# A change to a kernel

A Trainium2 kernel in Tile for eight cores. Each change is traced through the code before it is run; then its result is given, and at the end why.

## The inputs

From the reference program:

~~~python
kernel_name = 'mk_recurrent_d2_jaxref_r8_a2907b'
~~~

The reference program's inputs, by name, type and shape, before any split over the cores:

~~~text
L0_attn_inputs: bfloat16 [16, 512, 128]
L0_attn_Wq: bfloat16 [128, 128]
L0_attn_bq: bfloat16 [128]
L0_ffn_phi_w: bfloat16 [2048, 128]
L0_ffn_phi_b: bfloat16 [2048]
L0_ffn_expert_w: bfloat16 [64, 128, 128]
L0_ffn_expert_b: bfloat16 [64, 128]
L1_attn_W_in: bfloat16 [128, 128]
L1_attn_W_ig: bfloat16 [128, 128]
L1_attn_b_ig: bfloat16 [128]
L1_attn_W_rg: bfloat16 [128, 128]
L1_attn_b_rg: bfloat16 [128]
L1_attn_lam: bfloat16 [128]
L1_attn_W_out: bfloat16 [128, 128]
L1_attn_h0: bfloat16 [1, 1, 128]
L1_attn_norm_w: bfloat16 [128]
L1_ffn_W_r: bfloat16 [128, 128]
L1_ffn_W_k: bfloat16 [128, 128]
L1_ffn_W_v: bfloat16 [128, 128]
L1_ffn_mu_r: bfloat16 [128]
L1_ffn_mu_k: bfloat16 [128]
~~~

## The kernel

This version passes the check below.

~~~python
import numpy as np
import ml_dtypes
from concourse import mybir, bass
from concourse.libnrt import PhysicalAddress, get_dma_mask_from_physical, logical_to_physical_core_id
AF = mybir.ActivationFunctionType
ALU = mybir.AluOpType
AX = mybir.AxisListType
F32 = mybir.dt.float32
BF = mybir.dt.bfloat16
I32 = mybir.dt.int32
ENG = mybir.EngineType
SQD = float(1.0 / np.sqrt(np.float32(128.0)))
def input_shard_spec():
    ax = ("core_a", "core_b", "hbm")
    return {
        "L0_attn_inputs": (ax, None, None),
        "L0_ffn_expert_w": (ax, None, None),
        "L0_ffn_expert_b": (ax, None),
    }
def _table():
    k = np.arange(128)
    ident = np.eye(128)
    zd = (k[:, None] % 4 == np.arange(4)[None, :]).astype(np.float32)
    zc = (k[:, None] // 4 == np.arange(32)[None, :]).astype(np.float32)
    cent = np.eye(128) - 1.0 / 128
    avg = np.full((128, 128), 1.0 / 128)
    ones = np.ones((128, 128))
    sel = np.zeros((128, 256))
    for i in range(2):
        for m in range(128):
            sel[4 * i + m % 4, 128 * i + m] = 1.0
    return np.concatenate([ident, zd, zc, ones, cent, avg, sel], axis=1).astype(ml_dtypes.bfloat16)
def kernel(tc, ins, outs):
    nc = tc.nc
    V, S, G, T = nc.vector, nc.scalar, nc.gpsimd, nc.tensor
    out = outs[0]
    groups = [list(range(8))]
    table = nc.inline_tensor(_table(), name="ctab")
    with (
        tc.sbuf_pool(name="sb", bufs=1) as sb,
        tc.sbuf_pool(name="wk", bufs=2) as wk,
        tc.psum_pool(name="pl", bufs=2) as pl,
        tc.psum_pool(name="pt", bufs=2) as pt,
        tc.psum_pool(name="pz", bufs=2) as pz,
        tc.psum_pool(name="px", bufs=2) as px,
    ):
        with tc.manual_schedule(engines={ENG.PE, ENG.DVE, ENG.Activation, ENG.Pool}):
            wrm = sb.tile([128, 256], BF, name="wrm")
            G.memset(wrm[:], 0.0)
            xt = sb.tile([128, 8, 128], BF, name="xt")
            xv = ins["L0_attn_inputs"].rearrange("b (p t) d -> p b (t d)", t=4)
            ph = sb.tile([128, 16, 128], BF, name="ph")
            phv = ins["L0_ffn_phi_w"].rearrange("(j p) d -> p j d", p=128)
            ct = sb.tile([128, 804], BF, name="ct")
            for b, eng in enumerate((nc.sync, S)):
                eng.dma_start(out=xt[:, 4 * b:4 * b + 4, :].rearrange("p t d -> p (t d)"), in_=xv[:, b, :])
            for g in range(2):
                S.dma_start(out=ph[:, 4 * g:4 * g + 4, :], in_=phv[:, 4 * g:4 * g + 4, :])
            S.preload_act_table_set("natural_log_exp_and_others")
            nc.sync.dma_start(out=ct[:, 0:292], in_=table[:, 0:292])
            pbr = sb.tile([16, 128], BF, name="pbr")
            nc.sync.dma_start(out=pbr[:], in_=ins["L0_ffn_phi_b"].rearrange("(j p) -> j p", j=16))
            for g in range(2, 4):
                nc.sync.dma_start(out=ph[:, 4 * g:4 * g + 4, :], in_=phv[:, 4 * g:4 * g + 4, :])
            vec = sb.tile([5, 128], BF, name="vec")
            names = ("L0_attn_bq", "L1_attn_b_ig", "L1_attn_b_rg", "L1_attn_lam", "L1_attn_h0", "L1_attn_norm_w", "L1_ffn_mu_r", "L1_ffn_mu_k")
            def load_row(i, tile, row):
                src = ins[names[i]]
                src = src[0] if names[i] == "L1_attn_h0" else src[:].unsqueeze(0)
                nc.sync.dma_start(out=tile[row:row + 1, :], in_=src)
            vec3 = sb.tile([3, 128], BF, name="vec3")
            for i in range(3):
                load_row(5 + i, vec3, i)
            wst = sb.tile([128, 7, 128], BF, name="wst")
            for i, nm in enumerate(("L1_attn_W_in", "L1_attn_W_ig", "L1_attn_W_rg", "L1_attn_W_out", "L1_ffn_W_r", "L1_ffn_W_k", "L1_ffn_W_v")):
                nc.sync.dma_start(out=wst[:, i, :], in_=ins[nm][:, :])
            for i in range(5):
                load_row(i, vec, i)
            wq = sb.tile([128, 128], BF, name="wq")
            nc.sync.dma_start(out=wq[:], in_=ins["L0_attn_Wq"][:, :])
            nc.sync.dma_start(out=ct[:, 292:804], in_=table[:, 292:804])
            ew = sb.tile([128, 8, 128], BF, name="ew")
            nc.sync.dma_start(out=ew[:], in_=ins["L0_ffn_expert_w"].rearrange("n d h -> d n h"))
            eb = sb.tile([8, 128], BF, name="eb")
            nc.sync.dma_start(out=eb[:], in_=ins["L0_ffn_expert_b"][:, :])
            pbrow = sb.tile([1, 2048], BF, name="pbrow")
            nc.sync.dma_start(out=pbrow[:], in_=ins["L0_ffn_phi_b"][:].unsqueeze(0))
            ident = ct[:, 0:128]
            zdm = ct[:, 128:132]
            zcm = ct[:, 132:164]
            ones = ct[:, 164:292]
            cent = ct[:, 292:420]
            avg = ct[:, 420:548]
            sel = ct[0:8, 548:804]
            eps5 = sb.tile([128, 1], F32, name="eps5")
            G.memset(eps5[:], 1e-5)
            eps6 = sb.tile([128, 1], F32, name="eps6")
            G.memset(eps6[:], 1e-6)
            eps16 = sb.tile([128, 1], F32, name="eps16")
            G.memset(eps16[:], 16e-6)
            onep = sb.tile([128, 1], F32, name="onep")
            G.memset(onep[:], 1.0 + 1e-6)
            eps8 = sb.tile([128, 1], F32, name="eps8")
            G.memset(eps8[:], 1e-8)
            mhalf = sb.tile([128, 8], F32, name="mhalf")
            G.memset(mhalf[:], -0.5)
            identf = sb.tile([128, 128], F32, name="identf")
            ttm = sb.tile([128, 2, 516], BF, name="ttm")
            G.memset(ttm[:], 0.0)
            VV = sb.tile([128, 8, 128], BF, name="VV")
            xTs = []
            for b in range(2):
                xT = sb.tile([128, 4, 130], BF, name=f"xT{b}")
                G.memset(xT[:, :, 0:2], 0.0)
                xTs.append(xT)
            xn = sb.tile([128, 8, 128], BF, name="xn")
            mv = sb.tile([128, 8, 2], F32, name="mv")
            rstd = sb.tile([128, 8], F32, name="rstd")
            lnv = sb.tile([128, 8], F32, name="lnv")
            xnT = sb.tile([128, 1024], BF, name="xnT")
            phB = sb.tile([128, 16, 128], BF, name="phB")
            pbT = sb.tile([128, 16], F32, name="pbT")
            st0 = sb.tile([128, 8, 6], F32, name="st0")
            pbp = sb.tile([16, 32, 4], BF, name="pbp")
            wp = pl.tile([128, 256], F32, tag="l", name="wp")
            def warm(n):
                for i in range(n):
                    T.matmul(wp[:], wrm[:, 0:128], wrm[:], start=True, stop=True)
            warm(14)
            def stats(ts):
                for t in ts:
                    V.bn_stats(st0[:, t, :], xt[:, t, :])
                for t in ts:
                    V.bn_aggr(mv[:, t, :], st0[:, t, :])
            def norm(b):
                sl = slice(4 * b, 4 * b + 4)
                S.activation(lnv[:, sl], mv[:, sl, 1], AF.Ln, bias=eps5[:])
                S.activation(rstd[:, sl], lnv[:, sl], AF.Exp, scale=-0.5)
            def xnorm(b):
                for t in (4 * b + 3, 4 * b, 4 * b + 1, 4 * b + 2):
                    eng = G if t == 7 else V
                    eng.tensor_scalar(xn[:, t, :], xt[:, t, :], mv[:, t, 0:1], rstd[:, t:t + 1], ALU.subtract, ALU.mult)
            def xturn(b):
                tp = px.tile([128, 512], BF, tag="x")
                for t in range(4):
                    T.transpose(tp[:, 128 * t:128 * t + 128], xn[:, 4 * b + t, :], ident)
                V.tensor_copy(xnT[:, 512 * b:512 * b + 512], tp[:])
            def phiturn(g, eng):
                tp = pt.tile([128, 4, 128], BF, tag="t")
                for j in range(4):
                    T.transpose(tp[:, j, :], ph[:, 4 * g + j, :], ident)
                o, i_ = phB[:, 4 * g:4 * g + 4, :].rearrange("d j (p l) -> d j l p", l=4), tp[:].rearrange("d j (l p) -> d j l p", l=4)
                if eng is S:
                    S.copy(o, i_)
                else:
                    V.tensor_copy(o, i_)
            fs = sb.tile([128, 5], F32, name="fs")
            fa = sb.tile([128, 1], F32, name="fa")
            fm = sb.tile([1, 1], F32, name="fm")
            fi = sb.tile([1, 1], I32, name="fi")
            stats(range(0, 4))
            norm(0)
            phiturn(0, S)
            warm(4)
            stats(range(4, 6))
            xnorm(0)
            stats(range(6, 8))
            xturn(0)
            norm(1)
            G.tensor_copy(pbp[:], pbr[:].rearrange("j (l p) -> j p l", l=4))
            bp = pz.tile([128, 16], BF, tag="z")
            T.transpose(bp[:], pbp[:].rearrange("j p l -> j (p l)"), ident[0:16, 0:16])
            S.copy(pbT[:], bp[:])
            xnorm(1)
        EB = sb.tile([128, 16, 1024], BF, name="EB")
        XS = sb.tile([128, 8, 256], BF, name="XS")
        XR = sb.tile([128, 8, 256], BF, name="XR")
        YA = sb.tile([128, 8, 256], BF, name="YA")
        OG = [[sb.tile([128, 8, 256], BF, name=f"OG{b}{h}") for h in range(2)] for b in range(2)]
        with tc.collective(replica_groups=groups, shared_outs=[XR[:], YA[:], OG[0][0][:], OG[0][1][:], OG[1][0][:], OG[1][1][:]], sems=6) as cc:
            dds = {}
            xps_ = {}
            def logits(j, hs=(0, 1)):
                for h in hs:
                    lp = pl.tile([128, 512], F32, tag="l")
                    T.matmul(lp[:], phB[:, j, :], xnT[:, 512 * h:512 * h + 512], start=True, stop=True)
                    S.activation(EB[:, j, 512 * h:512 * h + 512], lp[:], AF.Exp, bias=pbT[:, j:j + 1])
            def turn(j, n=8, zs=(0,)):
                dds.setdefault(j, [])
                for z0 in zs:
                    tp = pt.tile([128, n, 128], BF, tag="t", name=f"tp{j}{z0}")
                    zt = pz.tile([128, 4 * n], F32, tag="z", name=f"zt{j}{z0}")
                    for z in range(n):
                        e = EB[:, j, 128 * (z0 + z):128 * (z0 + z) + 128]
                        T.transpose(tp[:, z, :], e, ident)
                        T.matmul(zt[:, 4 * z:4 * z + 4], e, zdm, start=True, stop=True)
                    rd = wk.tile([128, 4 * n], BF, tag="rd", name=f"rd{j}{z0}")
                    with nc.allow_low_precision(reason="reciprocal of the group sum, a bf16 factor"):
                        V.reciprocal(rd[:], zt[:])
                    dd = wk.tile([128, n, 128], BF, tag=f"dd{n}", name=f"dd{j}{z0}")
                    V.tensor_tensor(dd[:].rearrange("z t (p l) -> z t p l", l=4), tp[:].rearrange("z t (p l) -> z t p l", l=4),
                                    rd[:].rearrange("z (t l) -> z t l", l=4).unsqueeze(2).broadcast_to([128, n, 32, 4]), ALU.mult)
                    dds[j] += [dd[:, z, :] for z in range(n)]
            def gatherx(j):
                if j % 2 == 0:
                    xps_[0] = px.tile([128, 2, 128], F32, tag="x", name=f"xp{j}")
                dd = dds.pop(j)
                for z in range(8):
                    T.matmul(xps_[0][:, j % 2, :], xn[:, z, :], dd[z], start=(z == 0), stop=(z == 7))
                if j % 2 == 1:
                    S.copy(XS[:, j // 2, :], xps_[0][:].rearrange("d j f -> d (j f)"))
            QT = sb.tile([128, 1024], BF, name="QT")
            QN = sb.tile([128, 1024], BF, name="QN")
            vc = sb.tile([128, 9], F32, name="vc")
            def qkv(k):
                b = k // 2
                bs = slice(512 * b, 512 * b + 512)
                if k == 0:
                    vps2 = pz.tile([128, 5], BF, tag="z")
                    T.transpose(vps2[:], vec[:], ident[0:5, 0:5])
                    V.tensor_copy(vc[:, 0:5], vps2[:])
                    V.tensor_scalar(vc[:, 8:9], vps2[:, 0:1], -SQD, None, ALU.mult)
                qp = px.tile([128, 512], BF if k % 2 else F32, tag="x", name=f"qp{k}")
                if k % 2 == 0:
                    T.matmul(qp[:], wq[:], xnT[:, bs], start=True, stop=True)
                    S.activation(QT[:, bs], qp[:], AF.Identity, bias=vc[:, 0:1])
                    V.tensor_scalar(QN[:, bs], qp[:], -SQD, vc[:, 8:9], ALU.mult, ALU.add)
                else:
                    for t in range(4):
                        T.transpose(qp[:, 128 * t:128 * t + 128], QT[:, 512 * b + 128 * t:512 * b + 128 * t + 128], ident)
                    S.copy(VV[:, 4 * b:4 * b + 4, :], qp[:].rearrange("p (t d) -> p t d", t=4))
            wT = sb.tile([128, 9, 128], BF, name="wT")
            hb = sb.tile([128, 2], F32, name="hb")
            la = sb.tile([128, 1], F32, name="la")
            c4 = sb.tile([128, 1], F32, name="c4")
            omu = sb.tile([128, 2], F32, name="omu")
            def weights(k):
                if k == 0:
                    V.tensor_scalar(hb[:], vc[:, 1:3], 0.5, None, ALU.mult)
                    V.tensor_scalar(la[:], vc[:, 3:4], -80.0, None, ALU.max)
                    S.activation(la[:], la[:], AF.Exp, scale=-1.0)
                elif k == 1:
                    V.tensor_scalar(la[:], la[:], 1.0, None, ALU.add)
                    V.reciprocal(la[:], la[:])
                elif k == 2:
                    S.activation(la[:], la[:], AF.Ln, bias=eps8[:])
                else:
                    V.tensor_scalar(c4[:], la[:], 4.0, None, ALU.mult)
            wps_ = {}
            def weights2(k):
                if k == 0:
                    vps3 = pz.tile([128, 3], BF, tag="z")
                    T.transpose(vps3[:], vec3[:], ident[0:3, 0:3])
                    V.tensor_copy(vc[:, 5:8], vps3[:])
                    wps_[0] = px.tile([128, 8, 128], BF, tag="x", name="wps")
                    for i in range(7):
                        T.transpose(wps_[0][:, i, :], wst[:, i, :], ident)
                    V.tensor_scalar(omu[:], vc[:, 6:8], -1.0, 1.0, ALU.mult, ALU.add)
                    return
                wps = wps_[0]
                if k == 1:
                    V.tensor_scalar(wT[:, 0, :], wps[:, 0, :], 0.5, None, ALU.mult)
                    V.tensor_copy(wT[:, 1:3, :], wps[:, 1:3, :])
                    S.activation(wT[:, 4, :], wps[:, 4, :], AF.Copy, scale=vc[:, 6:7])
                    S.activation(wT[:, 5, :], wps[:, 4, :], AF.Copy, scale=omu[:, 0:1])
                else:
                    V.tensor_scalar(wT[:, 3, :], wps[:, 3, :], vc[:, 5:6], None, ALU.mult)
                    V.tensor_copy(wT[:, 8, :], wps[:, 6, :])
                    S.activation(wT[:, 6, :], wps[:, 5, :], AF.Copy, scale=vc[:, 7:8])
                    S.activation(wT[:, 7, :], wps[:, 5, :], AF.Copy, scale=omu[:, 1:2])
            pE = [sb.tile([128, 4, 512], BF, name=f"pE{b}") for b in range(2)]
            pT = [sb.tile([128, 4, 4, 128], BF, name=f"pT{b}") for b in range(2)]
            mxs = [sb.tile([128, 4], F32, name=f"mx{b}") for b in range(2)]
            rsum = [sb.tile([128, 4], F32, name=f"rsum{b}") for b in range(2)]
            sps = {}
            def eprob(b, i, pool, tag, now=True):
                sp = pool.tile([128, 512], F32, tag=tag, name=f"sp{b}{i}")
                T.matmul(sp[:], QN[:, 512 * b + 128 * i:512 * b + 128 * i + 128], QT[:, 512 * b:512 * b + 512], start=True, stop=True)
                sps[b, i] = sp
                if now:
                    emin(b, i)
            def emin(b, i):
                V.tensor_reduce(mxs[b][:, i:i + 1], sps[b, i][:], AX.X, ALU.min)
            def eexp(b, i):
                S.activation(pE[b][:, i, :], sps.pop((b, i))[:], AF.Exp, scale=-1.0, bias=mxs[b][:, i:i + 1], accum_out=rsum[b][:, i:i + 1])
            ets = {}
            def eturn(b, h, pool=None, tag="t"):
                tp = (pool or pt).tile([128, 2, 4, 128], BF, tag=tag, name=f"et{b}{h}")
                for i in range(2):
                    for k in range(4):
                        T.transpose(tp[:, i, k, :], pE[b][:, 2 * h + i, 128 * k:128 * k + 128], ident)
                ets[b, h] = tp
            def eturned(b, h, eng=V):
                tp = ets.pop((b, h))
                o = pT[b][:, 2 * h:2 * h + 2, :, :]
                if eng is S:
                    S.copy(o, tp[:])
                else:
                    V.tensor_copy(o, tp[:])
            def safety(q):
                if q < 4:
                    jk = wk.tile([128, 512], BF, tag="jq")
                    pq = ph[:, 4 * q:4 * q + 4, :].rearrange("p j d -> p (j d)")
                    V.scalar_tensor_tensor(jk[:], pq, 16.0, pq, ALU.mult, ALU.mult, accum_out=fs[:, q:q + 1])
                elif q == 4:
                    jk = wk.tile([128, 512], BF, tag="jq")
                    S.activation(jk[:, 0:16], pbT[:], AF.Square, accum_out=fs[:, 4:5])
                    V.tensor_copy(identf[:], ident)
                elif q == 5:
                    V.tensor_reduce(fa[:], fs[:], AX.X, ALU.add)
                elif q == 6:
                    fp = pz.tile([1, 128], F32, tag="z")
                    T.transpose(fp[:], fa[:], identf[:])
                    V.reduce_max(fm[:], fp[:], axis=AX.X)
                    V.tensor_scalar(fi[:], fm[:], 400.0, None, ALU.is_ge)
            zps = {}
            def zmm(b, ts):
                if b not in zps:
                    zps[b] = pz.tile([128, 4, 32], F32, tag="z", name=f"zp{b}")
                for t in ts:
                    for j in range(16):
                        T.matmul(zps[b][:, t, :], EB[:, j, 512 * b + 128 * t:512 * b + 128 * t + 128], zcm, start=(j == 0), stop=(j == 15))
            with tc.manual_schedule(engines={ENG.PE, ENG.DVE, ENG.Activation, ENG.Pool}):
                logits(0, (0,))
                logits(1, (0,))
                xturn(1)
                logits(0, (1,))
                logits(1, (1,))
                for j in range(16):
                    if j < 15:
                        turn(j)
                    else:
                        turn(15, 4, (0, 4))
                    if j < 3:
                        phiturn(j + 1, V)
                    if 13 <= j < 15:
                        eexp(0, j - 13)
                    if j + 2 < 16:
                        logits(j + 2)
                    if j >= 1:
                        gatherx(j - 1)
                    if j < 3:
                        weights2(j)
                    if 3 <= j < 10:
                        safety(j - 3)
                    if 8 <= j < 12:
                        qkv(j - 8)
                    if 9 <= j < 13:
                        weights(j - 9)
                    if j == 12:
                        eprob(0, 0, px, "x")
                    elif j == 13:
                        eprob(0, 1, pz, "z")
                eprob(0, 2, pl, "l", now=False)
                eprob(0, 3, pl, "l", now=False)
                gatherx(15)
                eprob(1, 0, px, "x", now=False)
                emin(0, 2)
                eexp(0, 2)
                emin(0, 3)
                zmm(0, (0,))
                eprob(1, 1, pz, "z", now=False)
                zmm(0, (1, 2, 3))
            rv = nc.values_load(fi[:], min_val=0, max_val=1)
            with tc.If(rv):
                lg = wk.tile([128, 2048], F32, tag="lg", bufs=1)
                ls = wk.tile([128, 2048], F32, tag="ls", bufs=1)
                cb = wk.tile([128, 2048], BF, tag="cb", bufs=1)
                xs = wk.tile([128, 2048], F32, tag="xs", bufs=1)
                V.memset(xs[:], 0.0)
                full = lambda a: a[:].rearrange("z (j p l) -> z j p l", j=16, l=4)
                with tc.For_i(0, 1024, 128) as t0:
                    for q in range(4):
                        lp = pl.tile([128, 512], F32, tag="l")
                        T.matmul(lp[:], xnT[:, bass.ds(t0, 128)], phB[:, 4 * q:4 * q + 4, :], start=True, stop=False)
                        T.matmul(lp[:].rearrange("z (j p l) -> z j p l", j=4, l=4), ones[0:1, :],
                                 pbrow[:, 512 * q:512 * q + 512].rearrange("o (j l p) -> o j p l", j=4, l=4), start=False, stop=True)
                        V.tensor_copy(lg[:, 512 * q:512 * q + 512], lp[:])
                    for d in range(2):
                        if d == 0:
                            red = lambda a: a[:].rearrange("z (j p l) -> z j l p", j=16, l=4)
                            n, sh = 64, lambda a: a[:].rearrange("z (j l) -> z j l", l=4).unsqueeze(2).broadcast_to([128, 16, 32, 4])
                            ax = AX.X
                        else:
                            red = lambda a: a[:].rearrange("z (j p l) -> z p j l", j=16, l=4)
                            n, sh = 32, lambda a: a[:].unsqueeze(1).unsqueeze(3).broadcast_to([128, 16, 32, 4])
                            ax = AX.XY
                        m = wk.tile([128, n], F32, tag=f"fm{d}", bufs=1)
                        mo = m[:] if d else m[:].rearrange("z (j l) -> z j l", l=4)
                        V.tensor_reduce(mo, red(lg), ax, ALU.max)
                        V.tensor_tensor(full(ls), full(lg), sh(m), ALU.subtract)
                        S.activation(ls[:], ls[:], AF.Exp)
                        V.tensor_reduce(mo, red(ls), ax, ALU.add)
                        V.reciprocal(m[:], m[:])
                        V.tensor_tensor(full(cb), full(ls), sh(m), ALU.mult)
                        if d == 0:
                            for q in range(4):
                                xq = px.tile([128, 512], F32, tag="x")
                                T.matmul(xq[:], xn[:].rearrange("p t d -> p (t d)")[:, bass.ds(t0, 128)], cb[:, 512 * q:512 * q + 512], start=True, stop=True)
                                V.tensor_tensor(xs[:, 512 * q:512 * q + 512], xs[:, 512 * q:512 * q + 512], xq[:], ALU.add)
                        else:
                            for h in range(2):
                                tp = pt.tile([128, 8, 128], BF, tag="t")
                                for j in range(8):
                                    T.transpose(tp[:, j, :], cb[:, 1024 * h + 128 * j:1024 * h + 128 * j + 128], ident)
                                V.tensor_copy(EB[:, 8 * h:8 * h + 8, bass.ds(t0, 128)], tp[:])
                G.tensor_copy(XS[:].rearrange("d r f -> d (r f)"), xs[:])
                V.memset(zps[0][:], 1.0)
            inc = cc.remote_dma_broadcast_einops(XR[:], XS[:], remote_sem=cc.sems[0], rearrange="R p S f -> S p R f")
            cc.wait_inc(cc.sems[0], inc, acquire=[XR[:]])
            RC = sb.tile([128, 1024], BF, name="RC")
            tdm = sb.tile([128, 1], F32, name="tdm")
            ysb = sb.tile([128, 256], BF, name="ysb")
            def combine(b):
                rcb = wk.tile([128, 4, 32], BF, tag="rcb")
                zf = zps[b][:].rearrange("z t p -> z (t p)")
                if b == 0:
                    rcf = wk.tile([128, 128], F32, tag="rcf")
                    S.activation(rcf[:], zf, AF.Ln)
                    S.activation(rcb[:].rearrange("z t p -> z (t p)"), rcf[:], AF.Exp, scale=-1.0)
                else:
                    with nc.allow_low_precision(reason="reciprocal of the expert sum, a bf16 factor"):
                        V.reciprocal(rcb[:].rearrange("z t p -> z (t p)"), zf)
                return rcb
            rcxs = {}
            def rcexp(b, rcb):
                rcxs[b] = wk.tile([128, 4, 32, 4], BF, tag="rcx", name=f"rcx{b}")
                (V if b else G).tensor_copy(rcxs[b][:], rcb[:].unsqueeze(3).broadcast_to([128, 4, 32, 4]))
            def rcturn(b):
                rp = pt.tile([128, 512], BF, tag="t")
                for t in range(4):
                    T.transpose(rp[:, 128 * t:128 * t + 128], rcxs[b][:, t].rearrange("z p l -> z (p l)"), ident)
                if b:
                    S.copy(RC[:, 512 * b:512 * b + 512], rp[:])
                else:
                    V.tensor_copy(RC[:, 512 * b:512 * b + 512], rp[:])
            def cmul(b, js, eng):
                for j in js:
                    o = EB[:, j:j + 2, 512 * b:512 * b + 512]
                    eng.tensor_tensor(o, o, RC[:, 512 * b:512 * b + 512].unsqueeze(1).broadcast_to([128, 2, 512]), ALU.mult)
            sat = sb.tile([128, 8, 128], BF, name="sat")
            ops_ = {}
            def rsumr(b):
                V.tensor_scalar(rsum[b][:], rsum[b][:], 2.0, None, ALU.mult)
                V.reciprocal(rsum[b][:], rsum[b][:])
            def attend(b, h):
                if b == 0:
                    op = pt.tile([128, 2, 128], F32, tag="t")
                elif h == 0:
                    ops_[2] = pz.tile([128, 4, 128], F32, tag="z", name="op1")
                if b:
                    op = ops_[2][:, 2 * h:2 * h + 2, :]
                else:
                    op = op[:]
                for g in range(2):
                    for k in range(4):
                        T.matmul(op[:, g, :], pT[b][:, 2 * h + g, k, :], VV[:, 4 * b + k, :], start=(k == 0), stop=(k == 3))
                ops_[b, h] = op
            def sates(b, h):
                op = ops_.pop((b, h))
                for g in range(2):
                    c = 2 * h + g
                    S.activation(sat[:, 4 * b + c, :], op[:, g, :], AF.Copy, scale=rsum[b][:, c:c + 1])
            winT, wigT, wrgT, woutT, wrA, wrB, wkA, wkB, wvT = (wT[:, i, :] for i in range(9))
            def expert():
                yield
                xc = sb.tile([128, 256], BF, name="xc")
                xps = px.tile([128, 256], F32, tag="x")
                for r in range(8):
                    T.matmul(xps[:], ident, XR[:, r, :], start=(r == 0), stop=(r == 7))
                V.tensor_scalar(xc[:], xps[:], -33000.0, 65000.0, ALU.max, ALU.min)
                yield
                cps = px.tile([128, 256], F32, tag="x")
                T.matmul(cps[:], cent, xc[:], start=True, stop=True)
                xsq = sb.tile([128, 256], BF, name="xsq")
                S.activation(xsq[:], cps[:], AF.Square)
                yield
                vps = pz.tile([128, 256], F32, tag="z")
                T.matmul(vps[:], avg, xsq[:], start=True, stop=True)
                lnx = sb.tile([128, 256], F32, name="lnx")
                S.activation(lnx[:], vps[:], AF.Ln, bias=eps5[:])
                S.activation(lnx[:], lnx[:], AF.Exp, scale=-0.5)
                S.activation(tdm[:], lnx[:, 0:1], AF.Tanh)
                yield
                xh = sb.tile([128, 256], F32, name="xh")
                V.tensor_tensor(xh[:], cps[:], lnx[:], ALU.mult)
                yield
                S.activation(ttm[:].rearrange("d i (l c) -> d i l c", c=129)[:, :, :, 0:128:4],
                             xh[:].rearrange("d (i p l) -> d i l p", i=2, l=4), AF.Tanh)
                yield
                yps = px.tile([128, 256], F32, tag="x")
                for i in range(2):
                    T.matmul(yps[:, 128 * i:128 * i + 128], sel[:, 128 * i:128 * i + 128], eb[:], start=(i == 0), stop=False, skip_group_check=True)
                for i in range(2):
                    for l in range(4):
                        T.matmul(yps[:, 128 * i:128 * i + 128], ttm[:, i, 128 * l:128 * l + 128], ew[:, 4 * i + l, :], start=False, stop=(l == 3), skip_group_check=True)
                V.tensor_copy(ysb[:], yps[:])
                inc = cc.remote_dma_broadcast_einops(YA[:], ysb[:], remote_sem=cc.sems[1], repeat="R p f -> S p R f")
                cc.wait_inc(cc.sems[1], inc, acquire=[YA[:]])
            with tc.manual_schedule(engines={ENG.PE, ENG.DVE, ENG.Activation, ENG.Pool}):
                ex = expert()
                eexp(0, 3)
                emin(1, 0)
                eexp(1, 0)
                eprob(1, 2, px, "x", now=False)
                eprob(1, 3, pl, "l", now=False)
                r0 = combine(0)
                rcexp(0, r0)
                emin(1, 1)
                eexp(1, 1)
                emin(1, 2)
                eexp(1, 2)
                emin(1, 3)
                eexp(1, 3)
                next(ex)
                next(ex)
                rcturn(0)
                cmul(0, (12, 14, 10), G)
                zmm(1, (0,))
                next(ex)
                eturn(0, 0)
                eturned(0, 0)
                next(ex)
                eturn(0, 1)
                cmul(0, (0, 2), V)
                next(ex)
                zmm(1, (1, 2, 3))
                r1 = combine(1)
                rsumr(0)
                rsumr(1)
                eturn(1, 0)
                eturn(1, 1, px, "x")
                next(ex)
                eturned(0, 1, S)
                eturned(1, 0, S)
                rcexp(1, r1)
                for _ in ex:
                    pass
                rcturn(1)
                attend(0, 0)
                sates(0, 0)
                cmul(0, (4, 6, 8), V)
                attend(0, 1)
                eturned(1, 1, S)
                attend(1, 0)
                sates(0, 1)
                sates(1, 0)
                cmul(1, (10, 12, 14), G)
                cmul(1, (0, 2, 4, 6, 8), V)
            x1 = sb.tile([128, 8, 128], BF, name="x1")
            x2 = [sb.tile([128, 512], BF, name=f"x2{b}") for b in range(2)]
            mv1 = sb.tile([128, 8, 2], F32, name="mv1")
            ve1 = sb.tile([128, 8], F32, name="ve1")
            rs1 = sb.tile([128, 8], F32, name="rs1")
            st_ = [dict() for _ in range(2)]
            yps_ = {}
            xns_ = {}
            sgs_ = {}
            def ymm(b, ts, js=range(16)):
                for t in ts:
                    if t % 2 == 0 and js[0] == 0:
                        yps_[b, t // 2] = (px if b else pl).tile([128, 2, 128], F32, tag="x" if b else "l", name=f"yp{b}{t}")
                    yp = yps_[b, t // 2]
                    for j in js:
                        tt0 = 512 * b + 128 * t
                        T.matmul(yp[:, t % 2, :], EB[:, j, tt0:tt0 + 128], YA[:, j // 2, 128 * (j % 2):128 * (j % 2) + 128], start=(j == 0), stop=(j == 15))
            def ygate(b, h):
                yp = yps_[b, h]
                th = wk.tile([128, 2, 128], BF, tag="th")
                S.activation(th[:], yp[:], AF.Tanh, scale=0.5)
                sg = wk.tile([128, 2, 128], BF, tag="sg")
                V.scalar_tensor_tensor(sg[:], th[:], 1.0, yp[:], ALU.add, ALU.mult)
                sgs_[b, h] = sg
            def yadd(b, h, between=lambda: None):
                sl = slice(4 * b + 2 * h, 4 * b + 2 * h + 2)
                sg = sgs_.pop((b, h))
                V.tensor_tensor(sg[:], sg[:], sat[:, sl, :], ALU.mult)
                between()
                V.tensor_tensor(x1[:, sl, :], sg[:], xt[:, sl, :], ALU.add)
            def ystat(b, h, between=lambda: None):
                ts = range(4 * b, 4 * b + 4) if h is None else range(4 * b + 2 * h, 4 * b + 2 * h + 2)
                sl = slice(ts[0], ts[-1] + 1)
                for t in ts:
                    V.bn_stats(st0[:, t, :], x1[:, t, :])
                between()
                for t in ts:
                    V.bn_aggr(mv1[:, t, :], st0[:, t, :])
                V.tensor_scalar(ve1[:, sl], mv1[:, sl, 1], 1e-5, None, ALU.add)
                G.tensor_tensor(rs1[:, sl], ve1[:, sl], mhalf[:, sl], ALU.pow)
            def ynorm(b, h):
                xn1 = wk.tile([128, 2, 128], BF, tag="xn1", name=f"xn1{b}{h}")
                for k in range(2):
                    t = 4 * b + 2 * h + k
                    V.tensor_scalar(xn1[:, k, :], x1[:, t, :], mv1[:, t, 0:1], rs1[:, t:t + 1], ALU.subtract, ALU.mult)
                xns_[b, h] = xn1
            def yturn(b, h):
                tp = pt.tile([128, 2, 128], BF, tag="t")
                for k in range(2):
                    T.transpose(tp[:, k, :], xns_[b, h][:, k, :], ident)
                V.tensor_copy(xTs[b][:, 2 * h:2 * h + 2, 2:130], tp[:])
            nat = "p (q t) -> p t q"
            def gate_mm(b, order, between=lambda: None):
                xT = xTs[b]
                cur = [xT[:, t, 2:130] for t in range(4)]
                prv = [xT[:, 3, 1:129], cur[0], cur[1], cur[2]]
                spec = dict(gr=(pl, "l", wrgT, None), kp=(px, "x", wkA, wkB), gi=(pt, "t", wigT, None), rp=(pl, "l", wrA, wrB), gp=(pz, "z", winT, None))
                for n in order:
                    pool, tag, wa, wb = spec[n]
                    ps = pool.tile([128, 512], F32, tag=tag, name=f"{n}{b}")
                    for t in range(4):
                        o = ps[:, 128 * t:128 * t + 128]
                        for k, (w, x) in enumerate(((wa, cur[t]), (wb, prv[t]))):
                            if w is not None:
                                l, r = (x, w) if n == "rp" else (w, x)
                                T.matmul(o, l, r, start=(k == 0), stop=(k == 1 or wb is None))
                    st_[b][n] = ps
                    if n == "kp":
                        between()
            def new(b, n, dt=BF):
                st_[b][n] = wk.tile([128, 512], dt, tag=n, name=f"{n}{b}")
                return st_[b][n][:]
            def g_thr(b):
                S.activation(st_[b]["gr"][:], st_[b]["gr"][:], AF.Tanh, scale=0.5, bias=hb[:, 1:2])
            def g_kr(b, eng):
                if eng is S:
                    S.activation(new(b, "kr"), st_[b]["kp"][:], AF.Relu)
                else:
                    V.tensor_scalar(new(b, "kr"), st_[b]["kp"][:], 0.0, None, ALU.max)
            def g_ka(b):
                kr = st_[b]["kr"][:]
                V.tensor_tensor(kr, kr, kr, ALU.mult)
            def g_a2(b):
                aa = st_[b]["aa"][:]
                G.tensor_tensor(new(b, "a2", F32), aa, aa, ALU.mult)
            def g_thi(b):
                S.activation(new(b, "thi"), st_[b]["gi"][:], AF.Tanh, scale=0.5, bias=hb[:, 0:1])
            def g_thf(b):
                S.activation(new(b, "thf"), st_[b]["rp"][:], AF.Tanh, scale=0.5)
            def g_ix(b):
                V.scalar_tensor_tensor(new(b, "ix").rearrange(nat, t=4), st_[b]["thi"][:].rearrange("p (t q) -> p t q", t=4), 1.0,
                                       st_[b]["gp"][:].rearrange("p (t q) -> p t q", t=4), ALU.add, ALU.mult)
            def g_vp(b):
                vp = pz.tile([128, 512], F32, tag="z", name=f"vp{b}")
                for t in range(4):
                    T.matmul(vp[:, 128 * t:128 * t + 128], st_[b]["kr"][:, 128 * t:128 * t + 128], wvT, start=True, stop=True)
                st_[b]["vp"] = vp
            def g_aa(b):
                S.activation(new(b, "aa", F32).rearrange(nat, t=4), st_[b]["gr"][:].rearrange("p (t q) -> p t q", t=4), AF.Exp, scale=c4[:], bias=c4[:])
            def g_ff(b):
                V.scalar_tensor_tensor(new(b, "ff"), st_[b]["thf"][:], 1.0, st_[b]["vp"][:], ALU.add, ALU.mult)
            def g_thg(b):
                S.activation(new(b, "thg"), st_[b]["ff"][:], AF.Tanh, scale=0.25)
            def g_g2p(b):
                d = st_[b]
                G.tensor_tensor(new(b, "g2f", F32), d["thg"][:], d["ff"][:], ALU.mult)
                G.tensor_tensor(new(b, "g2"), d["g2f"][:], d["ff"][:], ALU.add)
            def root(b):
                d = st_[b]
                S.activation(new(b, "uu"), d["a2"][:], AF.Sqrt, scale=-1.0, bias=onep[:])
            def recur(b, part=None):
                d = st_[b]
                if part != 1:
                    hh, hsq = d["hh"], d["hsq"]
                    vs = pt.tile([128, 4], F32, tag="t", name=f"vs{b}")
                    for t in range(4):
                        T.matmul(vs[:, t:t + 1], hsq[:, t:512:4], avg[:, 0:1], start=True, stop=True)
                    sp = [px.tile([128, 256], F32, tag="x", name=f"so{b}{h}") for h in range(2)]
                    for t in range(4):
                        T.matmul(sp[t // 2][:, 128 * (t % 2):128 * (t % 2) + 128], hh[:, t:512:4], woutT, start=True, stop=True)
                    d.update(sp=sp, vs=vs)
                if part != 0:
                    vs = d["vs"]
                    rl = wk.tile([128, 4], F32, tag="rl", name=f"rl{b}")
                    rr = wk.tile([128, 4], F32, tag="rr", name=f"rr{b}")
                    if b:
                        S.activation(rl[:], vs[:], AF.Sqrt, scale=16.0, bias=eps16[:])
                        V.reciprocal(rr[:], rl[:])
                    else:
                        V.tensor_scalar(rl[:], vs[:], 16.0, 16e-6, ALU.mult, ALU.add)
                        G.tensor_tensor(rr[:], rl[:], mhalf[:, 0:4], ALU.pow)
                    d.update(rr=rr)
            def finish(b, h, before_add=lambda: None):
                d = st_[b]
                g2, sp, rr = d["g2"], d["sp"], d["rr"]
                c = slice(256 * h, 256 * h + 256)
                for t in (2 * h, 2 * h + 1):
                    k = slice(128 * t, 128 * t + 128)
                    sk = sp[h][:, 128 * (t % 2):128 * (t % 2) + 128]
                    if h:
                        S.activation(d["hsq"][:, k], sk, AF.Copy, scale=rr[:, t:t + 1])
                    else:
                        V.scalar_tensor_tensor(g2[:, k], sk, rr[:, t:t + 1], g2[:, k], ALU.mult, ALU.mult)
                if h:
                    V.tensor_tensor(g2[:, c], g2[:, c], d["hsq"][:, c], ALU.mult)
                before_add()
                V.tensor_tensor(x2[b][:, c], g2[:, c], x1[:, 4 * b + 2 * h:4 * b + 2 * h + 2, :].rearrange("p t d -> p (t d)"), ALU.add)
            def gather():
                parts = [(b, h) for b in range(2) for h in range(2)]
                for arm in tc.SwitchCoreId([ENG.Pool, ENG.SP], n=256):
                    me = arm.logical % 8
                    base = (arm.logical - me) % 128
                    phys = [logical_to_physical_core_id(base + r, arm.node_id_4, trn_type="TRN2") for r in range(8)]
                    if me:
                        pa = PhysicalAddress.from_phys(phys[0], node_id=arm.node_id_4)
                        for b, h in parts:
                            cc.remote_dma(OG[b][h][:, me, :], x2[b][:, 256 * h:256 * h + 256], remote_sem=cc.sems[2 + 2 * b + h], pid=pa.pnc, routing_id=pa.rid,
                                          dma_engine_mask=get_dma_mask_from_physical(phys[me], phys[0]))
                    else:
                        tot = sum(get_dma_mask_from_physical(phys[r], phys[0]).bit_count() for r in range(1, 8))
                        ov = out.rearrange("(r b) (p t) d -> b p r (t d)", b=2, t=4)
                        for b in range(2):
                            G.dma_start(out=ov[b, :, 0, :], in_=x2[b][:])
                        for b, h in parts:
                            cc.wait_inc(cc.sems[2 + 2 * b + h], tot, acquire=[OG[b][h][:]])
                            nc.sync.dma_start(out=ov[b, :, 1:8, 256 * h:256 * h + 256], in_=OG[b][h][:, 1:8, :])
            with tc.manual_schedule(engines={ENG.PE, ENG.DVE, ENG.Activation, ENG.Pool}):
                ymm(0, (0, 1))
                ygate(0, 0)
                yadd(0, 0)
                ystat(0, 0)
                ymm(0, (2, 3))
                ygate(0, 1)
                attend(1, 1)
                sates(1, 1)
                yadd(0, 1)
                ystat(0, 1)
                ynorm(0, 0)
                ymm(1, (0, 1, 2))
                ynorm(0, 1)
                ygate(1, 0)
                yturn(0, 0)
                yturn(0, 1)
                ymm(1, (3,), range(0, 8))
                gate_mm(0, ("gr",))
                ymm(1, (3,), range(8, 16))
                g_thr(0)
                gate_mm(0, ("gi", "rp", "gp", "kp"))
                yadd(1, 0)
                ystat(1, 0)
                ygate(1, 1)
                g_aa(0)
                g_a2(0)
                yadd(1, 1)
                ystat(1, 1)
                g_thi(0)
                g_thf(0)
                S.preload_act_table_set("sqrt_and_others")
                kw = px.tile([128, 256], F32, tag="x", name="kw")
                def keep(n):
                    for i in range(n):
                        T.matmul(kw[:], wrm[:, 0:128], wrm[:], start=True, stop=True)
                keep(10)
                ynorm(1, 0)
                yturn(1, 0)
                keep(6)
                root(0)
                ynorm(1, 1)
                g_kr(0, V)
                yturn(1, 1)
                g_ka(0)
                g_ix(0)
                gate_mm(1, ("gr",))
                g_vp(0)
                gate_mm(1, ("kp", "rp", "gi", "gp"))
                g_ff(0)
                d0 = st_[0]
                V.tensor_tensor(d0["ix"][:], d0["ix"][:], d0["uu"][:], ALU.mult)
                hh0 = new(0, "hh")
                S.activation(tdm[:], d0["uu"][:, 511:512], AF.Tanh)
                g_thr(1)
                g_kr(1, S)
                g_ka(1)
                V.tensor_tensor_scan(hh0, d0["aa"][:], d0["ix"][:], vc[:, 4:5], ALU.mult, ALU.add)
                g_vp(1)
                g_thf(1)
                g_aa(1)
                g_a2(1)
                g_thi(1)
                g_thg(0)
                g_ff(1)
                V.tensor_tensor(new(0, "hsq"), hh0, hh0, ALU.mult)
                recur(0, 0)
                g_thg(1)
                recur(0, 1)
                S.preload_act_table_set("sqrt_and_others")
                g_ix(1)
                V.scalar_tensor_tensor(new(0, "g2"), d0["thg"][:], 1.0, d0["ff"][:], ALU.add, ALU.mult)
                g_g2p(1)
                root(1)
                d1 = st_[1]
                finish(0, 0, lambda: V.tensor_tensor(d1["ix"][:], d1["ix"][:], d1["uu"][:], ALU.mult))
                V.tensor_tensor_scan(new(1, "hh"), d1["aa"][:], d1["ix"][:], vc[:, 4:5], ALU.mult, ALU.add)
                V.tensor_tensor(new(1, "hsq"), st_[1]["hh"][:], st_[1]["hh"][:], ALU.mult)
                finish(0, 1)
                recur(1)
                finish(1, 0)
                finish(1, 1)
            gather()
~~~

## The check

Each version is built for the chip and then run in the instruction-level simulator with its race detector on. The run must end, and the outputs must be finite and agree with the reference within bounds. A version can fail by a data race, a semaphore race, a deadlock, NaN or inf, wrong values, a read of memory that it has not written, or a refusal by the build. The simulator fills memory that was never written with NaN and refuses most reads of bytes that still belong to an earlier tile. Tile gives a tile its slot at its first write; tiles of one tag take their slots in the order in which the code first writes them, while other ready work may be reordered; a deadlock over slots is found when the kernel is built. The race detector takes semaphore waits and drains, with what follows from them, as order. Queue order serves between TensorE's matmuls and transposes, except in the row-tile case below; on another engine it does not order a compute instruction's write after an earlier compute instruction's read, whatever the distance. It also counts as data races, when nothing orders them, two engines on one PSUM bank and 32-partition quadrant, reads included; two matmuls from different row tiles of one tiling mode into one bank and quadrant; and two Pool instructions in which different Q7 cores both read or both write the same 16 partitions, the cores being counted from each operand's start partition. A wait on an engine's compute instruction covers its earlier compute instructions. Most reads of SBUF or PSUM bytes last written under another tensor's name are refused, padding included.

## Change 1, to the kernel above

~~~diff
--- before.py
+++ after.py
@@ -352,8 +352,8 @@
                     elif j == 13:
                         eprob(0, 1, pz, "z")
                 eprob(0, 2, pl, "l", now=False)
+                gatherx(15)
                 eprob(0, 3, pl, "l", now=False)
-                gatherx(15)
                 eprob(1, 0, px, "x", now=False)
                 emin(0, 2)
                 eexp(0, 2)
@@ -361,6 +361,8 @@
                 zmm(0, (0,))
                 eprob(1, 1, pz, "z", now=False)
                 zmm(0, (1, 2, 3))
+                eexp(0, 3)
+                eprob(1, 2, pl, "l", now=False)
             rv = nc.values_load(fi[:], min_val=0, max_val=1)
             with tc.If(rv):
                 lg = wk.tile([128, 2048], F32, tag="lg", bufs=1)
@@ -371,7 +373,7 @@
                 full = lambda a: a[:].rearrange("z (j p l) -> z j p l", j=16, l=4)
                 with tc.For_i(0, 1024, 128) as t0:
                     for q in range(4):
-                        lp = pl.tile([128, 512], F32, tag="l")
+                        lp = pt.tile([128, 512], F32, tag="t")
                         T.matmul(lp[:], xnT[:, bass.ds(t0, 128)], phB[:, 4 * q:4 * q + 4, :], start=True, stop=False)
                         T.matmul(lp[:].rearrange("z (j p l) -> z j p l", j=4, l=4), ones[0:1, :],
                                  pbrow[:, 512 * q:512 * q + 512].rearrange("o (j l p) -> o j p l", j=4, l=4), start=False, stop=True)
@@ -499,10 +501,8 @@
                 cc.wait_inc(cc.sems[1], inc, acquire=[YA[:]])
             with tc.manual_schedule(engines={ENG.PE, ENG.DVE, ENG.Activation, ENG.Pool}):
                 ex = expert()
-                eexp(0, 3)
                 emin(1, 0)
                 eexp(1, 0)
-                eprob(1, 2, px, "x", now=False)
                 eprob(1, 3, pl, "l", now=False)
                 r0 = combine(0)
                 rcexp(0, r0)
@@ -511,13 +511,13 @@
                 emin(1, 2)
                 eexp(1, 2)
                 emin(1, 3)
-                eexp(1, 3)
                 next(ex)
                 next(ex)
                 rcturn(0)
                 cmul(0, (12, 14, 10), G)
                 zmm(1, (0,))
                 next(ex)
+                eexp(1, 3)
                 eturn(0, 0)
                 eturned(0, 0)
                 next(ex)
~~~

### Trace

1. Diff in order.
- `gatherx(15)` moves ahead of `eprob(0, 3, pl, ...)`: PE order, plus its ACT copy into `XS[:, 7, :]`.
- `eexp(0, 3)` and `eprob(1, 2, ...)` move to the end of the first collective block. The latter's tag changes from px "x" to pl "l".
- The fallback's `lp` changes from pl "l" to pt "t", same [128,512] F32.
- `eexp(0, 3)` and `eprob(1, 2, px, ...)` leave the next block.
- `eexp(1, 3)` moves behind the third `next(ex)`.

2. Does `gatherx(15)` have its inputs earlier? `turn(15, 4, (0, 4))` has put eight slices in `dds[15]`, and `xps_[0]` was opened by `gatherx(14)` at j=15. The eight matmuls fill half 1 of xp14, start at z=0, stop at z=7. Half 0 is already finished, so the second start's clearing of the bank's bits costs nothing: the Trainium skill's PSUM page says bits are cleared, not data. `S.copy` then covers both halves. `eprob(1, 0, px)` still comes after it, and takes xp12's slot, freed by the copy in `gatherx(13)`. That question closes.

3. Tag "l", two slots. The last logits tiles are those of `logits(15)` at j=13, each read by one Exp. sp02 and sp03 take their slots. sp12 is the third: does its release precede it? `emin(0, 2)` and `eexp(0, 2)` read sp02, both written above `zmm(0, (0,))`; neither depends on sp12. sp03's readers are `emin(0, 3)` and now `eexp(0, 3)`, also before sp12. PE therefore waits on ACT work that needs nothing later from PE.

4. sp13 in the next block is the fourth. With `eexp(0, 3)` issued in the earlier block, sp03 is released while sp12 stays live to `eexp(1, 2)`. Two slots hold sp12 and sp13. The next "l" tiles are yp00 and yp02 in `ymm(0, ...)`, after `eexp(1, 2)` and `eexp(1, 3)`. No cycle there.

5. Operands of the early sp12: `QN[:, 768:896]` and `QT[:, 512:1024]`. `qkv(2)` at j=10 writes both halves for b=1. The single matmul has start and stop set and fills 512 fp32, one bank. Does `eexp(0, 3)` have its minimum? `emin(0, 3)` writes `mxs[0][:, 3:4]` above it. Its outputs `pE0[:, 3]` and `rsum[0][:, 3]` are first read in `eturn(0, 1)` and `rsumr(0)`, later.

6. Fallback slots. Is something in pt live over the If? The last "t" tiles are the two of `turn(15)`, consumed by the V multiply into dd; rp comes after the If. In one trip: lp q=0..3 alternate over two slots, each freed by `V.tensor_copy(lg...)`; then, for d=1, two `tp` of 8*128*2 = 2048 bytes, freed by the copy into EB. The lp tile is 512*4 = 2048 bytes, so the slot does not grow. The next trip's lp needs those copies. The first tp depends on lp, never the reverse. Across the If, sp10 holds px, leaving one slot for `xq` (each freed by its add); sp12 holds pl, which the fallback no longer uses; zps0 and sp11 hold pz, unused there except the memset of zps0. Eight trips fit.

7. px in the next block without sp12: xps takes xp14's slot, cps takes sp10's after `eexp(1, 0)`, et11 takes xps's after the clamp into `xc`, yps takes cps's after `xh`. `xh` is written at the fifth `next(ex)`, before `eturn(1, 1, px, "x")`; yps comes in the final loop. One allocation fewer, and every release stands earlier.

8. `eexp(1, 3)` now follows the Square on ACT. Square waits for cps, which needs xc and XR; XR's arrival needs only XS and the peers. `emin(1, 3)` precedes xc on DVE and needs sp13 alone. Does anybody before the third `next` need `pE1[:, 3]`, `rsum[1]` or sp13's slot? `rcturn(0)`, `cmul` and `zmm(1, (0,))` do not. zps1 needs a "z" slot from zps0 or sp11, whose readers `combine(0)` and `eexp(1, 1)` are earlier on ACT. `eturn(1, 1)` and `rsumr(1)` come later. No wait points backward.

9. Bank sharing: every new pairing is a different tile in its own bank, and reuse goes through Tile's release waits. No semaphore of the collective changes. Each `sps.pop` key is set before it and popped once.

10. Weighing: no fault was found. The riskiest access is sp12's write in the slot of sp02, with sp12 kept live over the If; `eexp(0, 2)` closes the first part and the fallback's move to pt keeps the second free of contention. The forecast is a pass.

Verdict before the run: it passes the check (chance of passing: 90 in 100).

### Result

The version passed the check.

## Why change 1 passed

A near version deadlocked:

~~~text
concourse.bass_interp.DeadlockException: Deadlock detected!
Tile lp_1091 (needed by I-1073, BassTileConditionalBlock from kernel.py::367) is waiting for a slot of tag 'l' of pool 'pl' (bufs=2); only 1 of that tag's slots is held (by sp12_1056), but this control-flow block can't start until as many are free as its body uses.
If the tiles on a line above must be live at the same time, raise bufs= for their tag or give some of them another tag.
Core 0, ins I-1155, InstRemoteDMABroadcastHostgenTriggerAnt from kernel.py::411 deadlocked waiting for instruction I-1153, InstTensorCopy from kernel.py::409 to complete in instruction I-1155
[cut]
~~~

From that version to this one:

~~~diff
--- before.py
+++ after.py
@@ -374,5 +374,5 @@
                 with tc.For_i(0, 1024, 128) as t0:
                     for q in range(4):
-                        lp = pl.tile([128, 512], F32, tag="l")
+                        lp = pt.tile([128, 512], F32, tag="t")
                         T.matmul(lp[:], xnT[:, bass.ds(t0, 128)], phB[:, 4 * q:4 * q + 4, :], start=True, stop=False)
                         T.matmul(lp[:].rearrange("z (j p l) -> z j p l", j=4, l=4), ones[0:1, :],
~~~

The riskiest spot is `sp12`, whose matmul now sits ahead of `tc.If(rv)` in `pl`. Its last reader, `eexp(1, 2)`, stands on ACT behind `combine(0)`, whose `Ln` reads `zps[0]`. The If writes that tile with `V.memset(zps[0][:], 1.0)`. So `sp12` cannot be released until the If is done.

The near version kept `lp = pl.tile([128, 512], F32, tag="l")` inside the If. The message gives the deciding rule: the control-flow block cannot start until as many slots of a tag are free as its body uses. With `bufs=2` and only `sp12_1056` holding one, the block waited for a slot that only work behind it could free. The one differing line moves `lp` to `pt`, tag "t". There the last tiles before the If, from `turn(15, 4, (0, 4))`, are consumed by the multiply into `dd`, and `rp` comes after it.

In the kernel before the change `lp` also used `pl` while `sp03` was read after the If in the code. What likely protected it: `eexp(0, 3)` was the next block's first ACT instruction and needed nothing from the If, so it could be scheduled ahead. `eexp(1, 0)`, ahead of `combine(0)`, likely frees `sp10` for `xq` in the same way.

On a chip. No chip run of this version is shown, and a pass in the simulator leaves that open.

The trace in hindsight. Step 6 decided it: it found `pt` empty at the If and `sp12` holding `pl`, "which the fallback no longer uses". Its words "sp10 holds px, leaving one slot for `xq`" are likely false: `emin(1, 0)` and `eexp(1, 0)` precede `combine(0)`, need nothing from the If and can release `sp10` first. One free slot would not be enough if the body uses two of tag "x", by the rule in the message; its count for that tag is not printed. The trace never stated that rule, and judged `xq` by trips instead. The recounts in steps 2 to 5, 7 and 8 agree with the code. The pass settles the slot doubts in `pl`, `pt` and `px` for the build.

To carry over. When a PSUM tile is made to live across a Tile If, check whether its last reader is queued behind work that needs the If, and count the slots of that same tag that the If's body uses for tiles first written inside it, since the block starts only when as many are free.
